# A change to a kernel

A Trainium2 kernel in raw Bass. Each change is traced through the code before it is run; then its result is given, and at the end why.

## The inputs

From the reference program:

~~~python
kernel_name = 'mk_xattn_ffn_d1_seqx_r4_502e00'
~~~

The reference program's inputs, by name, type and shape:

~~~text
x: float32 [2, 1024, 256]
ctx_1024: float32 [2, 154, 256]
mask_BxSxS2_bk0: bool [2, 1024, 154]
L0_xattn_W_attn: float32 [256, 512]
L0_ffn_gate_w: float32 [8, 256]
L0_ffn_w1: float32 [8, 256, 256]
L0_ffn_b1: float32 [8, 256]
L0_ffn_w2: float32 [8, 256, 256]
L0_ffn_b2: float32 [8, 256]
L0_ffn_w3: float32 [8, 256, 256]
L0_ffn_b3: float32 [8, 256]
L0_ffn_sw1: float32 [512, 256]
L0_ffn_sw2: float32 [512, 256]
L0_ffn_sw3: float32 [256, 512]
~~~

## The kernel

This version passes the check below.

~~~python
import numpy as np
import concourse.bass as bass
from concourse import mybir
from contextlib import ExitStack
F32 = mybir.dt.float32
BF16 = mybir.dt.bfloat16
I32 = mybir.dt.int32
U8 = mybir.dt.uint8
U32 = mybir.dt.uint32
ALU = mybir.AluOpType
ACT = mybir.ActivationFunctionType
AX = mybir.AxisListType
B, S, KEYS, D = 2, 1024, 154, 256
H, E, TOP, I = 256, 8, 2, 512
P = 128
KD = D // P
TILES = B * S // P
G = 4
GROUPS = TILES // G
GT = G * P
IC = I // P
SLOTS = TOP * TILES + E - 1
U = 3
assert SLOTS % U == 0
XR = 8
GR = 4
EPS = 1e-5
FAR = -1e30
ORDER = [("qk", 0), ("pt", 0), ("pv", 0), ("ht", 0)]
ORDER += [("qk", 1), ("s", 0, 0), ("pt", 1), ("s", 0, 1), ("pv", 1), ("s", 0, 2), ("ht", 1)]
ORDER += [("qk", 2), ("s", 0, 3), ("pt", 2), ("zo", 0), ("pv", 2), ("s", 1, 0), ("ht", 2)]
ORDER += [("qk", 3), ("s", 1, 1), ("pt", 3), ("s", 1, 2), ("pv", 3), ("s", 1, 3), ("ht", 3)]
ORDER += [("choose",), ("zo", 1), ("place",)]
ORDER += [("xs", 0), ("s", 2, 0), ("xs", 1), ("s", 2, 1), ("xs", 2), ("s", 2, 2), ("xs", 3), ("s", 2, 3)]
ORDER += [("xs", 4), ("zo", 2), ("xs", 5), ("xs", 6), ("xs", 7)]
ORDER += [("s", 3, 0), ("s", 3, 1), ("s", 3, 2), ("s", 3, 3), ("zo", 3)]
def build(nc, x_in, xt_in, ctx_in, mask_in, wa_in, wb_in, gate_in, w13_in, b13_in, w2_in, b2_in,
          sw1_in, sw2_in, sw3_in, out, xs_dram, ys_dram):
    stack = ExitStack()
    with stack:
        def sb(name, shape, dt=F32):
            return stack.enter_context(nc.sbuf_tensor(name, shape, dt))
        def ps(name, shape, dt=F32):
            return stack.enter_context(nc.psum_tensor(name, shape, dt))
        def sem(name):
            return stack.enter_context(nc.semaphore(name))
        ident = sb("ident", [P, P])
        before = sb("before", [P, P], BF16)
        ones = sb("ones", [P, P], BF16)
        expert8 = sb("expert8", [P, E])
        slot_no = sb("slot_no", [1, SLOTS])
        half = sb("half", [P, G])
        zeros = sb("zeros", [P, D])
        w13 = sb("w13", [P, E, KD, 2 * H])
        w2 = sb("w2", [P, E, KD, D])
        sw1 = sb("sw1", [P, KD, I])
        sw2 = sb("sw2", [P, KD, I])
        sw3 = sb("sw3", [P, IC, D])
        b13 = sb("b13", [P, E, 2 * H])
        b2 = sb("b2", [P, E, D])
        gate = sb("gate", [P, KD, E])
        waT = sb("waT", [P, KD, D])
        wb = sb("wb", [P, KD, D])
        wbT = sb("wbT", [P, KD, D])
        def views(name, sizes, arena=None):
            n = sum(int(np.prod(shape)) for shape in sizes.values())
            arena = arena if arena is not None else sb(name, [P, n])
            found, at = {}, 0
            for key, shape in sizes.items():
                size = int(np.prod(shape))
                ap = arena[:, at:at + size]
                if len(shape) > 1:
                    names = "abcd"[:len(shape)]
                    ap = ap.rearrange(f"p ({' '.join(names)}) -> p {' '.join(names)}", **dict(zip(names, shape)))
                found[key] = ap
                at += size
            return arena, found
        arena, early = views("arena", {
            "ctx": (B, 2, D), "ctxc": (B, 2, D), "ctxT": (B, KD, 2 * P), "ctxcT": (B, KD, 2 * P), "ew": (B, 2, D),
            "xT": (KD, 2, GT), "masked": (G, KEYS), "expd": (G, KEYS), "prob": (G, 2 * P), "probT": (2, GT)})
        _, late = views("arena", {
            "xs": (XR, D), "xin": (U, D), "xinT": (U, KD, P), "u13": (U, 2 * H), "h1": (U, H), "h1T": (U, KD, P),
            "x2": (U, D), "y": (U, D), "yg": (GR, TOP, D)}, arena)
        ctx, ctxc, ctxT, ctxcT, ew = (early[k] for k in ("ctx", "ctxc", "ctxT", "ctxcT", "ew"))
        xT, masked, expd, prob, probT = (early[k] for k in ("xT", "masked", "expd", "prob", "probT"))
        xs, xin, xinT, u13, h1, h1T, x2, y, yg = late.values()
        x = sb("x", [P, TILES, D])
        mask = sb("mask", [P, TILES, KEYS], U8)
        h = sb("h", [P, TILES, D])
        hT = sb("hT", [P, GROUPS, KD, GT])
        bstat = sb("bstat", [P, 6])
        wstat = sb("wstat", [P, 6, 6])
        wmean = sb("wmean", [P, 6, 2])
        stat = sb("stat", [P, G, 6])
        mean = sb("mean", [P, 2, G, 2])
        vare = sb("vare", [P, 2, G])
        rstd = sb("rstd", [P, 2, G])
        top = sb("top", [P, G])
        nbias = sb("nbias", [P, G])
        total = sb("total", [P, G])
        scaled = sb("scaled", [P, G])
        rinv = sb("rinv", [P, G])
        gated = sb("gated", [P, 2, GT])
        hz = sb("hz", [P, IC, GT])
        logit = sb("logit", [P, TILES, E])
        best = sb("best", [P, TOP, TILES])
        equal = sb("equal", [P, TILES, E])
        number = sb("number", [P, TILES])
        chosen = sb("chosen", [P, TOP, TILES, E])
        rest = sb("rest", [P, TILES, E])
        expl = sb("expl", [P, TILES, E])
        part = sb("part", [P, TILES, E])
        weight = sb("weight", [P, TOP, TILES])
        lsum = sb("lsum", [P, TILES])
        either = sb("either", [P, TILES + 1, E], BF16)
        count = sb("count", [P, E], I32)
        ntile = sb("ntile", [P, E], I32)
        cum = sb("cum", [P, 4, E // 2 + E])
        base = sb("base", [P, E])
        spot = sb("spot", [P, TILES, E])
        place = sb("place", [P, TOP, TILES])
        place_i = sb("place_i", [P, TOP, TILES], U32)
        ended = sb("ended", [1, SLOTS, E])
        owner_f = sb("owner_f", [1, SLOTS])
        owner = sb("owner", [1, SLOTS], I32)
        pA = ps("pA", [P, G, D])
        pT = ps("pT", [P, 2, 512])
        pZ = ps("pZ", [P, 2, 512])
        pO = ps("pO", [P, G, D])
        pU = [pA[:, 0:2, :].rearrange("p a b -> p (a b)"), pA[:, 2:4, :].rearrange("p a b -> p (a b)"), pT[:, 0, :]]
        pXT = pT[:, 1, 0:KD * P]
        pHT = pZ[:, 0, 0:KD * P]
        p2 = [pZ[:, 1, 0:D], pO[:, 0, :], pO[:, 2, :]]
        s_const = sem("s_const")
        s_sel = sem("s_sel")
        s_x = [sem(f"s_xload{g}") for g in range(GROUPS)]
        s_xT = [sem(f"s_xT{g}") for g in range(2)]
        s_ctx = sem("s_ctx")
        s_ctx0 = sem("s_ctx0")
        s_wa = sem("s_wa")
        s_mask = sem("s_mask")
        s_gate = sem("s_gate")
        s_sw = sem("s_sw")
        s_we = sem("s_we")
        s_fill = sem("s_fill")
        s_center = sem("s_center")
        s_prepT = sem("s_prepT")
        s_prepE = sem("s_prepE")
        s_ewT = sem("s_ewT")
        s_ew = sem("s_ew")
        s_var = sem("s_var")
        s_eps = sem("s_eps")
        s_rstd = sem("s_rstd")
        s_qk = sem("s_qk")
        s_masked = sem("s_masked")
        s_nbias = sem("s_nbias")
        s_exp = sem("s_exp")
        s_prob = sem("s_prob")
        s_pt = sem("s_pt")
        s_ptA = sem("s_ptA")
        s_ptD = sem("s_ptD")
        s_pv = sem("s_pv")
        s_x1 = sem("s_x1")
        s_h = sem("s_h")
        s_ht = sem("s_ht")
        s_hTa = sem("s_hTa")
        s_hTd = sem("s_hTd")
        s_lg = sem("s_lg")
        s_logit = sem("s_logit")
        s_z1 = sem("s_z1")
        s_z2 = sem("s_z2")
        s_gated = sem("s_gated")
        s_hz = sem("s_hz")
        s_zo = sem("s_zo")
        s_zadd = sem("s_zadd")
        s_lmax = sem("s_lmax")
        s_expl = sem("s_expl")
        s_either = sem("s_either")
        s_rank = sem("s_rank")
        s_owner = sem("s_owner")
        s_xs = sem("s_xs")
        s_scat = [sem(f"s_scat{i}") for i in range(XR)]
        s_xin = [sem(f"s_xin{i}") for i in range(U)]
        s_xinP = sem("s_xinP")
        s_xinT = sem("s_xinT")
        s_u = sem("s_u")
        s_u13 = sem("s_u13")
        s_h1 = sem("s_h1")
        s_h1P = sem("s_h1P")
        s_h1T = sem("s_h1T")
        s_p2 = sem("s_p2")
        s_x2 = sem("s_x2")
        s_y = sem("s_y")
        s_yout = [sem(f"s_yout{i}") for i in range(U)]
        s_yg = [sem(f"s_yg{i}") for i in range(GR)]
        s_sum = sem("s_sum")
        s_out = sem("s_out")
        s_dve = sem("s_dve")
        xT_v = xt_in.rearrange("(k p) n -> p k n", p=P)
        x_v = x_in.rearrange("(t p) d -> p t d", p=P)
        xs_v = xs_dram.rearrange("(j p) d -> j p d", p=P)
        ys_v = ys_dram.rearrange("(j p) d -> j p d", p=P)
        out_v = out.rearrange("(t p) d -> t p d", p=P)
        LAST = SLOTS // U - 1
        def need(engine, semaphore, value):
            if not isinstance(value, int) or value > 0:
                engine.wait_ge(semaphore, value)
        def over_tiles(engine, tile):
            for n in range(2):
                for s in range(U):
                    tile(n * U + s, s, n)
            with engine.Fori(2, LAST) as n:
                for s in range(U):
                    tile(n * U + s, s, n)
            for s in range(U):
                tile(LAST * U + s, s, LAST)
        def is_first(j, lag):
            return isinstance(j, int) and j < lag
        def is_last(j, lead):
            return isinstance(j, int) and j + lead >= SLOTS
        block = stack.enter_context(nc.Block())
        @block.sync
        def _(sp):
            def load_group(g):
                if g >= 2:
                    sp.wait_ge(s_pv, g - 1)
                sp.dma_start(xT[:, :, g % 2, :], xT_v[:, :, g * GT:(g + 1) * GT]).then_inc(s_xT[g % 2], 16)
                sp.dma_start(x[:, g * G:(g + 1) * G, :], x_v[:, g * G:(g + 1) * G, :]).then_inc(s_x[g], 16)
            sp.wait_ge(s_ctx0, 1)
            sp.dma_start(ctx[:, :, 0, :], ctx_in[:, 0:P, :].rearrange("b p d -> p b d")).then_inc(s_ctx, 16)
            sp.dma_start(ctx[0:KEYS - P, :, 1, :], ctx_in[:, P:KEYS, :].rearrange("b p d -> p b d")).then_inc(s_ctx, 16)
            load_group(0)
            sp.dma_start(mask[:], mask_in).then_inc(s_mask, 16)
            sp.dma_start(gate[:], gate_in).then_inc(s_gate, 16)
            load_group(1)
            sp.dma_start(sw1[:], sw1_in).then_inc(s_sw, 16)
            sp.dma_start(sw2[:], sw2_in).then_inc(s_sw, 16)
            sp.dma_start(sw3[:], sw3_in).then_inc(s_sw, 16)
            load_group(2)
            load_group(3)
            sp.wait_ge(s_const, 1)
            sp.dma_start(xs_dram.rearrange("(j p) d -> p j d", p=P),
                         zeros[:].rearrange("p (o d) -> p o d", o=1).to_broadcast([P, SLOTS, D])).then_inc(s_fill, 16)
            sp.dma_start(w13[:], w13_in).then_inc(s_we, 16)
            sp.dma_start(w2[:], w2_in).then_inc(s_we, 16)
            sp.dma_start(b13[:], b13_in.to_broadcast([P, E, 2 * H])).then_inc(s_we, 16)
            sp.dma_start(b2[:], b2_in.to_broadcast([P, E, D])).then_inc(s_we, 16)
            for i in range(XR):
                sp.wait_ge(s_scat[i], 16 * (TOP * TILES // XR))
            def load(j, s):
                sp.dma_start(xin[:, s, :], xs_v[j]).then_inc(s_xin[s], 16)
            def store(j, s):
                sp.wait_ge(s_y, j + 1)
                sp.dma_start(ys_v[j], y[:, s, :]).then_inc(s_yout[s], 16)
            for j in range(U):
                load(j, j)
            def tile(j, s, n):
                if not is_last(j, U):
                    sp.wait_ge(s_xinP, j + 1)
                    load(j + U, s)
                if not is_first(j, 2):
                    store(j - 2, (s + 1) % U)
            over_tiles(sp, tile)
            store(SLOTS - 2, U - 2)
            store(SLOTS - 1, U - 1)
            for t in range(TILES):
                sp.wait_ge(s_sum, t + 1)
                sp.dma_start(out_v[t], x[:, t, :]).then_inc(s_out, 16)
            sp.wait_ge(s_out, 16 * TILES)
        @block.gpsimd
        def _(pool):
            nc.gpsimd.memset(ctx[:], 0.0).then_inc(s_ctx0, 1)
            nc.gpsimd.memset(ident[:], 0.0).then_inc(s_sel, 1)
            nc.gpsimd.memset(ones[:], 1.0).then_inc(s_sel, 1)
            nc.gpsimd.memset(half[:], -0.5).then_inc(s_sel, 1)
            nc.gpsimd.memset(prob[:], 0.0).then_inc(s_sel, 1)
            nc.gpsimd.memset(either[:], 0.0).then_inc(s_sel, 1)
            nc.gpsimd.memset(cum[:], 0.0).then_inc(s_sel, 1)
            nc.gpsimd.iota(expert8[:], pattern=[[1, E]], base=-E, channel_multiplier=0,
                           allow_small_or_imprecise_dtypes=True).then_inc(s_sel, 1)
            nc.gpsimd.iota(slot_no[:], pattern=[[1, SLOTS]], base=0, channel_multiplier=0,
                           allow_small_or_imprecise_dtypes=True).then_inc(s_sel, 1)
            pool.wait_ge(s_sel, 8)
            nc.gpsimd.affine_select(out=ident[:], in_=ident[:], compare_op=ALU.not_equal, fill=1.0, base=0,
                                    pattern=[[-1, P]], channel_multiplier=1).then_inc(s_sel, 1)
            nc.gpsimd.affine_select(out=before[:], in_=ones[:], compare_op=ALU.is_gt, fill=0.0, base=0,
                                    pattern=[[1, P]], channel_multiplier=-1).then_inc(s_sel, 1)
            nc.gpsimd.memset(zeros[:], 0.0).then_inc(s_const, 1)
            for stage in ORDER:
                if stage[0] in ("qk", "pv"):
                    n = 2 * stage[1] + (stage[0] == "pv")
                    if n == 0:
                        pool.wait_ge(s_sel, 10)
                    pool.wait_ge(s_var, n + 1)
                    nc.gpsimd.tensor_tensor(rstd[:, n % 2, :], vare[:, n % 2, :], half[:], ALU.pow).then_inc(s_rstd, 1)
            pool.wait_ge(s_fill, 16)
            for n in range(TOP * TILES):
                t, k = n // TOP, n % TOP
                pool.wait_ge(s_xs, n + 1)
                nc.gpsimd.indirect_dma_start(
                    out=xs_dram, out_offset=bass.IndirectOffsetOnAxis(ap=place_i[:, k, t:t + 1], axis=0),
                    in_=xs[:, n % XR, :], in_offset=None).then_inc(s_scat[n % XR], 16)
            for s in range(U):
                pool.wait_ge(s_yout[s], 16 * (SLOTS // U))
            for t in range(TILES):
                if t >= GR:
                    pool.wait_ge(s_sum, t - GR + 1)
                for k in range(TOP):
                    nc.gpsimd.indirect_dma_start(
                        out=yg[:, t % GR, k, :], out_offset=None, in_=ys_dram,
                        in_offset=bass.IndirectOffsetOnAxis(ap=place_i[:, k, t:t + 1], axis=0)
                    ).then_inc(s_yg[t % GR], 16)
        @block.scalar
        def _(act):
            act.dma_start(waT[:], wa_in).then_inc(s_wa, 16)
            act.dma_start(wb[:], wb_in).then_inc(s_wa, 16)
            for n, (dst, bank) in enumerate([(ctxT[:, 0], 0), (ctxT[:, 1], 1), (ctxcT[:, 0], 0), (ctxcT[:, 1], 1), (wbT[:], 0)]):
                act.wait_ge(s_prepT, n + 1)
                nc.scalar.activation(dst.rearrange("p k n -> p (k n)"), pT[:, bank, :], ACT.Copy).then_inc(s_prepE, 1)
            for b in range(B):
                act.wait_ge(s_ewT, b + 1)
                nc.scalar.activation(ew[:, b].rearrange("p k n -> p (k n)"), pZ[:, b, :], ACT.Copy).then_inc(s_ew, 1)
            n_s = 0
            for stage in ORDER:
                name, g = stage[0], stage[1] if len(stage) > 1 else None
                if name == "qk":
                    act.wait_ge(s_nbias, g + 1)
                    if g:
                        act.wait_ge(s_prob, g)
                    for i in range(G):
                        nc.scalar.activation(expd[:, i, :], masked[:, i, :], ACT.Exp, bias=nbias[:, i:i + 1],
                                             scale=rstd[:, 0, i:i + 1], accum_out=total[:, i:i + 1]).then_inc(s_exp, 1)
                if name == "pt":
                    act.wait_ge(s_pt, g + 1)
                    if g:
                        act.wait_ge(s_pv, g)
                    nc.scalar.activation(probT[:, 0, :], pT[:, 0, :], ACT.Copy).then_inc(s_ptA, 1)
                if name == "ht":
                    act.wait_ge(s_ht, g + 1)
                    nc.scalar.activation(hT[:, g, 0, :], pT[:, 0, :], ACT.Copy).then_inc(s_hTa, 1)
                if name == "s":
                    act.wait_ge(s_z1, n_s + 1)
                    if n_s >= 2:
                        act.wait_ge(s_hz, n_s - 1)
                    nc.scalar.activation(gated[:, n_s % 2, :], pZ[:, 0, :], ACT.Silu).then_inc(s_gated, 1)
                    n_s += 1
                if name == "choose":
                    act.wait_ge(s_lmax, 1)
                    nc.scalar.activation(expl[:], part[:], ACT.Exp).then_inc(s_expl, 1)
            def xin_copy(j, s):
                act.wait_ge(s_xinP, j + 1)
                nc.scalar.activation(xinT[:, s].rearrange("p k n -> p (k n)"), pXT, ACT.Copy).then_inc(s_xinT, 1)
            xin_copy(0, 0)
            xin_copy(1, 1)
            def tile(j, s, n):
                if not is_last(j, 2):
                    xin_copy(j + 2, (s + 2) % U)
                act.wait_ge(s_u13, j + 1)
                nc.scalar.activation(h1[:, s, :], u13[:, s, 0:H], ACT.Silu).then_inc(s_h1, 1)
            over_tiles(act, tile)
        @block.tensor
        def _(pe):
            pe.wait_ge(s_sel, 10)
            pe.wait_ge(s_ctx, 32)
            def turn(dst, src):
                return nc.tensor.transpose(dst, src, ident[:])
            for n, (src, bank) in enumerate([(ctx[:, 0], 0), (ctx[:, 1], 1), (ctxc[:, 0], 0), (ctxc[:, 1], 1), (wb, 0)]):
                if n >= 2:
                    pe.wait_ge(s_prepE, n - 1)
                    pe.wait_ge(s_center, min(n - 1, 3))
                for k in range(KD):
                    for c in range(2):
                        last = turn(pT[:, bank, (2 * k + c) * P:(2 * k + c + 1) * P], src[:, c, k * P:(k + 1) * P])
                last.then_inc(s_prepT, 1)
            pe.wait_ge(s_wa, 32)
            for b in range(B):
                for c in range(2):
                    for k in range(KD):
                        last = nc.tensor.matmul(pZ[:, b, c * D:(c + 1) * D], ctxT[:, b, k, c * P:(c + 1) * P], waT[:, k, :],
                                                start=(k == 0), stop=(k == KD - 1))
                last.then_inc(s_ewT, 1)
            pe.wait_ge(s_prepE, 5)
            pe.wait_ge(s_ew, 2)
            n_s = n_z = 0
            for stage in ORDER:
                name, g = stage[0], stage[1] if len(stage) > 1 else None
                b = g // (GROUPS // B) if g is not None else None
                if name == "qk":
                    pe.wait_ge(s_xT[g % 2], 16 * (g // 2 + 1))
                    if g:
                        pe.wait_ge(s_x1, g)
                    for i in range(G):
                        for k in range(KD):
                            last = nc.tensor.matmul(pA[:, i, 0:KEYS], xT[:, k, g % 2, i * P:(i + 1) * P],
                                                    ctxcT[:, b, k, 0:KEYS], start=(k == 0), stop=(k == KD - 1))
                    last.then_inc(s_qk, 1)
                if name == "pt":
                    pe.wait_ge(s_prob, g + 1)
                    if g:
                        pe.wait_ge(s_logit, g)
                    for c in range(2):
                        for i in range(G):
                            last = turn(pT[:, c, i * P:(i + 1) * P], prob[:, i, c * P:(c + 1) * P])
                    last.then_inc(s_pt, 1)
                if name == "pv":
                    pe.wait_ge(s_ptA, g + 1)
                    pe.wait_ge(s_ptD, g + 1)
                    for i in range(G):
                        cols = slice(i * P, (i + 1) * P)
                        for k in range(KD):
                            nc.tensor.matmul(pA[:, i, :], xT[:, k, g % 2, cols], wbT[:, k, :], start=(k == 0), stop=False)
                        for c in range(2):
                            last = nc.tensor.matmul(pA[:, i, :], probT[:, c, cols], ew[:, b, c, :], start=False, stop=(c == 1))
                    last.then_inc(s_pv, 1)
                if name == "ht":
                    pe.wait_ge(s_h, g + 1)
                    for k in range(KD):
                        for i in range(G):
                            last = turn(pT[:, k, i * P:(i + 1) * P], h[:, g * G + i, k * P:(k + 1) * P])
                    last.then_inc(s_ht, 1)
                    pe.wait_ge(s_hTa, g + 1)
                    pe.wait_ge(s_hTd, g + 1)
                    if g == 0:
                        pe.wait_ge(s_gate, 16)
                    for i in range(G):
                        for k in range(KD):
                            last = nc.tensor.matmul(pT[:, 0, i * E:(i + 1) * E], hT[:, g, k, i * P:(i + 1) * P], gate[:, k, :],
                                                    start=(k == 0), stop=(k == KD - 1))
                    last.then_inc(s_lg, 1)
                if name == "s":
                    c = stage[2]
                    if n_s == 0:
                        pe.wait_ge(s_sw, 48)
                    else:
                        pe.wait_ge(s_gated, n_s)
                    for k in range(KD):
                        last = nc.tensor.matmul(pZ[:, 0, :], sw1[:, k, c * P:(c + 1) * P], hT[:, g, k, :],
                                                start=(k == 0), stop=(k == KD - 1))
                    last.then_inc(s_z1, 1)
                    if n_s:
                        pe.wait_ge(s_hz, n_s)
                    for k in range(KD):
                        last = nc.tensor.matmul(pZ[:, 1, :], sw2[:, k, c * P:(c + 1) * P], hT[:, g, k, :],
                                                start=(k == 0), stop=(k == KD - 1))
                    last.then_inc(s_z2, 1)
                    n_s += 1
                if name == "zo":
                    pe.wait_ge(s_hz, n_s)
                    if n_z:
                        pe.wait_ge(s_zadd, n_z)
                    for i in range(G):
                        for c in range(IC):
                            last = nc.tensor.matmul(pO[:, i, :], hz[:, c, i * P:(i + 1) * P], sw3[:, c, :],
                                                    start=(c == 0), stop=(c == IC - 1))
                    last.then_inc(s_zo, 1)
                    n_z += 1
                if name == "place":
                    pe.wait_ge(s_either, 1)
                    cols = (TILES + 1) * E
                    nc.tensor.matmul(pT[:, 0, 0:cols], before[:], either[:].rearrange("p t e -> p (t e)"), start=True, stop=False)
                    for d in range(1, TILES + 1):
                        last = nc.tensor.matmul(pT[:, 0, d * E:cols], ones[:],
                                                either[:, 0:TILES + 1 - d, :].rearrange("p t e -> p (t e)"),
                                                start=False, stop=(d == TILES))
                    last.then_inc(s_rank, 1)
            pe.wait_ge(s_we, 64)
            pe.wait_ge(s_owner, 1)
            pe.wait_ge(s_zadd, GROUPS)
            def owner_of(j):
                return pe.value_load(owner[0:1, bass.ds(j, 1)], min_val=0, max_val=E - 1)
            def turn_in(j, s, n):
                pe.wait_ge(s_xin[s], 16 * (n + 1))
                need(pe, s_xinT, j)
                for k in range(KD):
                    last = turn(pXT[:, k * P:(k + 1) * P], xin[:, s, k * P:(k + 1) * P])
                last.then_inc(s_xinP, 1)
            def inner(j, s):
                e = owner_of(j)
                pe.wait_ge(s_xinT, j + 1)
                need(pe, s_u13, j + 1 - U)
                for k in range(KD):
                    last = nc.tensor.matmul(pU[s], xinT[:, s, k, :], w13[:, bass.ds(e, 1), k, :], start=(k == 0), stop=(k == KD - 1))
                last.then_inc(s_u, 1)
            def turn_h1(j, s):
                pe.wait_ge(s_h1, j + 1)
                need(pe, s_h1T, j)
                for k in range(KD):
                    last = turn(pHT[:, k * P:(k + 1) * P], h1[:, s, k * P:(k + 1) * P])
                last.then_inc(s_h1P, 1)
            def outer(j, s):
                e = owner_of(j)
                pe.wait_ge(s_h1T, j + 1)
                need(pe, s_x2, j + 1 - U)
                for k in range(KD):
                    last = nc.tensor.matmul(p2[s], h1T[:, s, k, :], w2[:, bass.ds(e, 1), k, :], start=(k == 0), stop=(k == KD - 1))
                last.then_inc(s_p2, 1)
            turn_in(0, 0, 0)
            turn_in(1, 1, 0)
            def tile(j, s, n):
                inner(j, s)
                if not is_first(j, 1):
                    turn_h1(j - 1, (s + 2) % U)
                if not is_last(j, 2):
                    turn_in(j + 2, (s + 2) % U, n + (s + 2) // U)
                if not is_first(j, 2):
                    outer(j - 2, (s + 1) % U)
            over_tiles(pe, tile)
            turn_h1(SLOTS - 1, U - 1)
            outer(SLOTS - 2, U - 2)
            outer(SLOTS - 1, U - 1)
        @block.vector
        def _(dve):
            chain = [0]
            def link(ins):
                chain[0] += 1
                ins.then_inc(s_dve, 1)
                dve.wait_ge(s_dve, chain[0])
            V = nc.vector
            dve.wait_ge(s_ctx, 32)
            for n in range(4):
                link(V.bn_stats(wstat[:, n, :], ctx[:, n // 2, n % 2, :]))
            for n in range(4):
                link(V.bn_aggr(wmean[:, n, :], wstat[:, n, :]))
            for n in range(4):
                ins = V.tensor_scalar(ctxc[:, n // 2, n % 2, :], ctx[:, n // 2, n % 2, :], wmean[:, n, 0:1], None, ALU.subtract)
                if n % 2:
                    ins.then_inc(s_center, 1)
            dve.wait_ge(s_wa, 32)
            for n in range(KD):
                link(V.bn_stats(wstat[:, 4 + n, :], wb[:, n, :]))
            for n in range(KD):
                link(V.bn_aggr(wmean[:, 4 + n, :], wstat[:, 4 + n, :]))
            for n in range(KD):
                ins = V.tensor_scalar(wb[:, n, :], wb[:, n, :], wmean[:, 4 + n, 0:1], None, ALU.subtract)
            ins.then_inc(s_center, 1)
            dve.wait_ge(s_sel, 10)
            def variances(g, which):
                for i in range(G):
                    ins = V.bn_stats(stat[:, i, :], x[:, g * G + i, :])
                link(ins)
                for i in range(G):
                    ins = V.bn_aggr(mean[:, which, i, :], stat[:, i, :])
                link(ins)
                V.tensor_scalar(vare[:, which, :], mean[:, which, :, 1], EPS, None, ALU.add).then_inc(s_var, 1)
            n_s = n_z = n_x = 0
            for stage in ORDER:
                name, g = stage[0], stage[1] if len(stage) > 1 else None
                if name == "qk":
                    dve.wait_ge(s_x[g], 16)
                    variances(g, 0)
                    dve.wait_ge(s_qk, g + 1)
                    if g == 0:
                        dve.wait_ge(s_mask, 16)
                    else:
                        dve.wait_ge(s_exp, G * g)
                    link(V.scalar_tensor_tensor(masked[:], mask[:, g * G:(g + 1) * G, :], FAR, pA[:, :, 0:KEYS], ALU.mult, ALU.add))
                    link(V.tensor_reduce(top[:], masked[:], AX.X, ALU.max))
                    dve.wait_ge(s_rstd, 2 * g + 1)
                    V.scalar_tensor_tensor(nbias[:], top[:], -1.0, rstd[:, 0, :], ALU.mult, ALU.mult).then_inc(s_nbias, 1)
                    dve.wait_ge(s_exp, G * (g + 1))
                    link(V.tensor_tensor(scaled[:], total[:], rstd[:, 0, :], ALU.mult))
                    link(V.reciprocal(rinv[:], scaled[:]))
                    if g:
                        dve.wait_ge(s_pt, g)
                    for i in range(G):
                        ins = V.tensor_scalar(prob[:, i, 0:KEYS], expd[:, i, :], rinv[:, i:i + 1], None, ALU.mult)
                    ins.then_inc(s_prob, 1)
                if name == "pt":
                    dve.wait_ge(s_pt, g + 1)
                    if g:
                        dve.wait_ge(s_pv, g)
                    V.tensor_copy(probT[:, 1, :], pT[:, 1, :]).then_inc(s_ptD, 1)
                if name == "pv":
                    dve.wait_ge(s_pv, g + 1)
                    for i in range(G):
                        t = g * G + i
                        ins = V.scalar_tensor_tensor(x[:, t, :], pA[:, i, :], rstd[:, 0, i:i + 1], x[:, t, :], ALU.mult, ALU.add)
                    ins.then_inc(s_x1, 1)
                    dve.wait_ge(s_x1, g + 1)
                    variances(g, 1)
                    dve.wait_ge(s_rstd, 2 * g + 2)
                    for i in range(G):
                        t = g * G + i
                        ins = V.tensor_scalar(h[:, t, :], x[:, t, :], mean[:, 1, i, 0:1], rstd[:, 1, i:i + 1], ALU.subtract, ALU.mult)
                    ins.then_inc(s_h, 1)
                if name == "ht":
                    dve.wait_ge(s_ht, g + 1)
                    V.tensor_copy(hT[:, g, 1, :], pT[:, 1, :]).then_inc(s_hTd, 1)
                    dve.wait_ge(s_lg, g + 1)
                    V.tensor_copy(logit[:, g * G:(g + 1) * G, :].rearrange("p t e -> p (t e)"), pT[:, 0, 0:G * E]).then_inc(s_logit, 1)
                if name == "s":
                    c = stage[2]
                    dve.wait_ge(s_z2, n_s + 1)
                    dve.wait_ge(s_gated, n_s + 1)
                    if c == 0 and n_z:
                        dve.wait_ge(s_zo, n_z)
                    V.tensor_tensor(hz[:, c, :], gated[:, n_s % 2, :], pZ[:, 1, :], ALU.mult).then_inc(s_hz, 1)
                    n_s += 1
                if name == "zo":
                    dve.wait_ge(s_zo, n_z + 1)
                    for i in range(0, G, 2):
                        t = g * G + i
                        ins = V.tensor_tensor(x[:, t:t + 2, :], pO[:, i:i + 2, :], x[:, t:t + 2, :], ALU.add)
                    ins.then_inc(s_zadd, 1)
                    n_z += 1
                if name == "choose":
                    def spread(ap):
                        return ap.rearrange("p (t o) -> p t o", o=1).to_broadcast([P, TILES, E])
                    numbers = expert8[:].rearrange("p (o e) -> p o e", o=1).to_broadcast([P, TILES, E])
                    def pick(k, src):
                        link(V.tensor_reduce(best[:, k, :], src, AX.X, ALU.max))
                        link(V.tensor_tensor(equal[:], src, spread(best[:, k, :]), ALU.is_equal))
                        link(V.tensor_tensor(equal[:], equal[:], numbers, ALU.mult))
                        link(V.tensor_reduce(number[:], equal[:], AX.X, ALU.min))
                        link(V.tensor_tensor(chosen[:, k], numbers, spread(number[:]), ALU.is_equal))
                    dve.wait_ge(s_logit, GROUPS)
                    pick(0, logit[:])
                    link(V.scalar_tensor_tensor(rest[:], chosen[:, 0], FAR, logit[:], ALU.mult, ALU.add))
                    pick(1, rest[:])
                    V.tensor_tensor(either[:, 0:TILES, :], chosen[:, 0], chosen[:, 1], ALU.add).then_inc(s_either, 1)
                    V.tensor_tensor(part[:], logit[:], spread(best[:, 0, :]), ALU.subtract).then_inc(s_lmax, 1)
                    dve.wait_ge(s_expl, 1)
                    link(V.tensor_reduce(lsum[:], expl[:], AX.X, ALU.add))
                    link(V.reciprocal(weight[:, 0, :], lsum[:]))
                    link(V.tensor_tensor(rest[:], expl[:], chosen[:, 1], ALU.mult))
                    link(V.tensor_reduce(lsum[:], rest[:], AX.X, ALU.add))
                    link(V.tensor_tensor(weight[:, 1, :], lsum[:], weight[:, 0, :], ALU.mult))
                if name == "place":
                    dve.wait_ge(s_rank, 1)
                    ranks = pT[:, 0, 0:TILES * E].rearrange("p (t e) -> p t e", e=E)
                    link(V.tensor_scalar(count[:], pT[:, 0, TILES * E:(TILES + 1) * E], float(P - 1), None, ALU.add))
                    link(V.tensor_scalar(ntile[:], count[:], P.bit_length() - 1, None, ALU.logical_shift_right))
                    lo = E // 2
                    link(V.tensor_copy(cum[:, 0, lo:], ntile[:]))
                    for n, d in enumerate((1, 2, 4)):
                        link(V.tensor_tensor(cum[:, n + 1, lo:], cum[:, n, lo:], cum[:, n, lo - d:lo - d + E], ALU.add))
                    link(V.tensor_tensor(base[:], cum[:, 3, lo:], cum[:, 0, lo:], ALU.subtract))
                    link(V.scalar_tensor_tensor(spot[:], base[:].rearrange("p (o e) -> p o e", o=1).to_broadcast([P, TILES, E]),
                                                float(P), ranks, ALU.mult, ALU.add))
                    for k in range(TOP):
                        link(V.tensor_tensor(rest[:], spot[:], chosen[:, k], ALU.mult))
                        link(V.tensor_reduce(place[:, k, :], rest[:], AX.X, ALU.add))
                    link(V.tensor_copy(place_i[:], place[:]))
                    link(V.tensor_tensor(ended[:], cum[0:1, 3, lo:].rearrange("p (o e) -> p o e", o=1).to_broadcast([1, SLOTS, E]),
                                         slot_no[:].rearrange("p (j o) -> p j o", o=1).to_broadcast([1, SLOTS, E]), ALU.is_le))
                    link(V.tensor_reduce(owner_f[:], ended[:], AX.X, ALU.add))
                    V.tensor_scalar(owner[:], owner_f[:], float(E - 1), None, ALU.min).then_inc(s_owner, 1)
                if name == "xs":
                    for n in range(4 * g, 4 * g + 4):
                        t, k = n // TOP, n % TOP
                        if n >= XR:
                            dve.wait_ge(s_scat[n % XR], 16 * (n // XR))
                        V.tensor_scalar(xs[:, n % XR, :], h[:, t, :], weight[:, k, t:t + 1], None, ALU.mult).then_inc(s_xs, 1)
            dve.wait_ge(s_we, 64)
            dve.wait_ge(s_owner, 1)
            def owner_of(j):
                return dve.value_load(owner[0:1, bass.ds(j, 1)], min_val=0, max_val=E - 1)
            def add_b13(j, s):
                e = owner_of(j)
                dve.wait_ge(s_u, j + 1)
                need(dve, s_h1, j + 1 - U)
                need(dve, s_y, j + 1 - U)
                V.tensor_tensor(u13[:, s, :], pU[s], b13[:, bass.ds(e, 1), :].rearrange("p o n -> p (o n)"), ALU.add).then_inc(s_u13, 1)
            def h1_copy(j, s):
                dve.wait_ge(s_h1P, j + 1)
                V.tensor_copy(h1T[:, s].rearrange("p k n -> p (k n)"), pHT).then_inc(s_h1T, 1)
            def result(j, s, n):
                e = owner_of(j)
                dve.wait_ge(s_p2, j + 1)
                V.tensor_tensor(x2[:, s, :], p2[s], b2[:, bass.ds(e, 1), :].rearrange("p o n -> p (o n)"), ALU.add).then_inc(s_x2, 1)
                need(dve, s_yout[s], 16 * n)
                dve.wait_ge(s_x2, j + 1)
                V.tensor_tensor(y[:, s, :], x2[:, s, :], u13[:, s, H:2 * H], ALU.mult).then_inc(s_y, 1)
            def tile(j, s, n):
                add_b13(j, s)
                if not is_first(j, 1):
                    h1_copy(j - 1, (s + 2) % U)
                if not is_first(j, 2):
                    result(j - 2, (s + 1) % U, n if s == 2 else n - 1)
            over_tiles(dve, tile)
            h1_copy(SLOTS - 1, U - 1)
            result(SLOTS - 2, U - 2, LAST)
            result(SLOTS - 1, U - 1, LAST)
            for t in range(TILES):
                dve.wait_ge(s_yg[t % GR], 16 * TOP * (t // GR + 1))
                link(V.tensor_tensor(x[:, t, :], x[:, t, :], yg[:, t % GR, 0, :], ALU.add))
                V.tensor_tensor(x[:, t, :], x[:, t, :], yg[:, t % GR, 1, :], ALU.add).then_inc(s_sum, 1)
def kernel(x, ctx_1024, mask_BxSxS2_bk0, L0_xattn_W_attn, L0_ffn_gate_w, L0_ffn_w1, L0_ffn_b1, L0_ffn_w2, L0_ffn_b2,
           L0_ffn_w3, L0_ffn_b3, L0_ffn_sw1, L0_ffn_sw2, L0_ffn_sw3):
    import concourse.bacc as bacc
    from concourse.bass_utils import run_bass_kernel_spmd
    def chunks(w):
        w = np.asarray(w)
        w = w.reshape(*w.shape[:-2], w.shape[-2] // P, P, w.shape[-1])
        return np.ascontiguousarray(np.moveaxis(w, -2, 0))
    def T(w):
        return np.swapaxes(np.asarray(w), -1, -2)
    flat = np.asarray(x).reshape(B * S, D)
    arrays = {
        "x": flat,
        "xt": T(flat),
        "ctx": ctx_1024,
        "mask": np.moveaxis(np.asarray(mask_BxSxS2_bk0).reshape(TILES, P, KEYS), 1, 0),
        "wa": chunks(T(L0_xattn_W_attn)[:D]),
        "wb": chunks(np.asarray(L0_xattn_W_attn)[:, D:]),
        "gate": chunks(T(L0_ffn_gate_w)),
        "w13": chunks(np.concatenate([T(L0_ffn_w1), T(L0_ffn_w3)], axis=-1)),
        "b13": np.concatenate([np.asarray(L0_ffn_b1), np.asarray(L0_ffn_b3)], axis=-1)[None],
        "w2": chunks(T(L0_ffn_w2)),
        "b2": np.asarray(L0_ffn_b2)[None],
        "sw1": chunks(T(L0_ffn_sw1)),
        "sw2": chunks(T(L0_ffn_sw2)),
        "sw3": chunks(T(L0_ffn_sw3)),
    }
    nc = bacc.Bacc("TRN2", target_bir_lowering=False, num_devices=1)
    args, given = [], {}
    for name, a in arrays.items():
        a = np.ascontiguousarray(a)
        given[f"in_{name}"] = a
        args.append(nc.dram_tensor(f"in_{name}", a.shape, mybir.dt.from_np(a.dtype), kind="ExternalInput").ap())
    out = nc.dram_tensor("out", (B * S, D), F32, kind="ExternalOutput").ap()
    xs_dram = nc.dram_tensor("xs_sorted", (SLOTS * P, D), F32, kind="Internal").ap()
    ys_dram = nc.dram_tensor("ys_sorted", (SLOTS * P, D), F32, kind="Internal").ap()
    build(nc, *args, out, xs_dram, ys_dram)
    r = run_bass_kernel_spmd(nc, [given], core_ids=[0])
    return r.results[0]["out"].reshape(B, S, D)
~~~

## The check

Each version is built for the chip and then run in the instruction-level simulator with its race detector on. The run must end, and the outputs must be finite and agree with the reference within bounds. A version can fail by a data race, a semaphore race, a deadlock, NaN or inf, wrong values, a read of memory that it has not written, or a refusal by the build. The simulator fills memory that was never written with NaN and refuses most reads of bytes that still belong to an earlier tile. The race detector takes semaphore waits and drains, with what follows from them, as order. Queue order serves between TensorE's matmuls and transposes, except in the row-tile case below; on another engine it does not order a compute instruction's write after an earlier compute instruction's read, whatever the distance. It also counts as data races, when nothing orders them, two engines on one PSUM bank and 32-partition quadrant, reads included; two matmuls from different row tiles of one tiling mode into one bank and quadrant; and two Pool instructions in which different Q7 cores both read or both write the same 16 partitions, the cores being counted from each operand's start partition. A wait on an engine's compute instruction covers its earlier compute instructions. Most reads of SBUF or PSUM bytes last written under another tensor's name are refused, padding included.

## Change 1, to the kernel above

~~~diff
--- before.py
+++ after.py
@@ -23,7 +23,8 @@
 U = 3
 assert SLOTS % U == 0
 XR = 8
-GR = 4
+XW = D + 1
+NOWHERE = 1e6
 EPS = 1e-5
 FAR = -1e30
 ORDER = [("qk", 0), ("pt", 0), ("pv", 0), ("ht", 0)]
@@ -50,7 +51,9 @@
         expert8 = sb("expert8", [P, E])
         slot_no = sb("slot_no", [1, SLOTS])
         half = sb("half", [P, G])
-        zeros = sb("zeros", [P, D])
+        padding = sb("padding", [P, XW])
+        place_out = sb("place_out", [P, TILES, TOP])
+        index = sb("index", [P, SLOTS], U32)
         w13 = sb("w13", [P, E, KD, 2 * H])
         w2 = sb("w2", [P, E, KD, D])
         sw1 = sb("sw1", [P, KD, I])
@@ -79,11 +82,11 @@
             "ctx": (B, 2, D), "ctxc": (B, 2, D), "ctxT": (B, KD, 2 * P), "ctxcT": (B, KD, 2 * P), "ew": (B, 2, D),
             "xT": (KD, 2, GT), "masked": (G, KEYS), "expd": (G, KEYS), "prob": (G, 2 * P), "probT": (2, GT)})
         _, late = views("arena", {
-            "xs": (XR, D), "xin": (U, D), "xinT": (U, KD, P), "u13": (U, 2 * H), "h1": (U, H), "h1T": (U, KD, P),
-            "x2": (U, D), "y": (U, D), "yg": (GR, TOP, D)}, arena)
+            "xs": (XR, XW), "xin": (U, XW), "xinT": (U, KD, P), "u13": (U, 2 * H), "h1": (U, H), "h1T": (U, KD, P),
+            "x2": (U, D), "y": (U, D)}, arena)
         ctx, ctxc, ctxT, ctxcT, ew = (early[k] for k in ("ctx", "ctxc", "ctxT", "ctxcT", "ew"))
         xT, masked, expd, prob, probT = (early[k] for k in ("xT", "masked", "expd", "prob", "probT"))
-        xs, xin, xinT, u13, h1, h1T, x2, y, yg = late.values()
+        xs, xin, xinT, u13, h1, h1T, x2, y = late.values()
         x = sb("x", [P, TILES, D])
         mask = sb("mask", [P, TILES, KEYS], U8)
         h = sb("h", [P, TILES, D])
@@ -192,14 +195,18 @@
         s_x2 = sem("s_x2")
         s_y = sem("s_y")
         s_yout = [sem(f"s_yout{i}") for i in range(U)]
-        s_yg = [sem(f"s_yg{i}") for i in range(GR)]
+        s_yg = [sem(f"s_yg{t}") for t in range(TILES)]
+        s_index = sem("s_index")
+        s_half = sem("s_half")
         s_sum = sem("s_sum")
         s_out = sem("s_out")
         s_dve = sem("s_dve")
         xT_v = xt_in.rearrange("(k p) n -> p k n", p=P)
         x_v = x_in.rearrange("(t p) d -> p t d", p=P)
         xs_v = xs_dram.rearrange("(j p) d -> j p d", p=P)
-        ys_v = ys_dram.rearrange("(j p) d -> j p d", p=P)
+        ys_v = ys_dram.rearrange("(t p k) d -> t p (k d)", p=P, k=TOP)
+        yg = [h[:, 2 * t:2 * t + 2, :].rearrange("p k d -> p (k d)") for t in range(TILES // 2)]
+        yg += [hT[:, g, k, :] for g in range(GROUPS) for k in range(KD)]
         out_v = out.rearrange("(t p) d -> t p d", p=P)
         LAST = SLOTS // U - 1
         def need(engine, semaphore, value):
@@ -238,9 +245,9 @@
             sp.dma_start(sw3[:], sw3_in).then_inc(s_sw, 16)
             load_group(2)
             load_group(3)
-            sp.wait_ge(s_const, 1)
+            sp.wait_ge(s_const, 2)
             sp.dma_start(xs_dram.rearrange("(j p) d -> p j d", p=P),
-                         zeros[:].rearrange("p (o d) -> p o d", o=1).to_broadcast([P, SLOTS, D])).then_inc(s_fill, 16)
+                         padding[:].rearrange("p (o d) -> p o d", o=1).to_broadcast([P, SLOTS, XW])).then_inc(s_fill, 16)
             sp.dma_start(w13[:], w13_in).then_inc(s_we, 16)
             sp.dma_start(w2[:], w2_in).then_inc(s_we, 16)
             sp.dma_start(b13[:], b13_in.to_broadcast([P, E, 2 * H])).then_inc(s_we, 16)
@@ -249,20 +256,18 @@
                 sp.wait_ge(s_scat[i], 16 * (TOP * TILES // XR))
             def load(j, s):
                 sp.dma_start(xin[:, s, :], xs_v[j]).then_inc(s_xin[s], 16)
-            def store(j, s):
-                sp.wait_ge(s_y, j + 1)
-                sp.dma_start(ys_v[j], y[:, s, :]).then_inc(s_yout[s], 16)
             for j in range(U):
                 load(j, j)
             def tile(j, s, n):
                 if not is_last(j, U):
                     sp.wait_ge(s_xinP, j + 1)
+                    sp.wait_ge(s_index, j + 1)
                     load(j + U, s)
-                if not is_first(j, 2):
-                    store(j - 2, (s + 1) % U)
             over_tiles(sp, tile)
-            store(SLOTS - 2, U - 2)
-            store(SLOTS - 1, U - 1)
+            for s in range(U):
+                sp.wait_ge(s_yout[s], 16 * (SLOTS // U))
+            for t in range(TILES):
+                sp.dma_start(yg[t], ys_v[t]).then_inc(s_yg[t], 16)
             for t in range(TILES):
                 sp.wait_ge(s_sum, t + 1)
                 sp.dma_start(out_v[t], x[:, t, :]).then_inc(s_out, 16)
@@ -285,7 +290,10 @@
                                     pattern=[[-1, P]], channel_multiplier=1).then_inc(s_sel, 1)
             nc.gpsimd.affine_select(out=before[:], in_=ones[:], compare_op=ALU.is_gt, fill=0.0, base=0,
                                     pattern=[[1, P]], channel_multiplier=-1).then_inc(s_sel, 1)
-            nc.gpsimd.memset(zeros[:], 0.0).then_inc(s_const, 1)
+            nc.gpsimd.memset(padding[:, 0:D], 0.0).then_inc(s_const, 1)
+            nc.gpsimd.memset(padding[:, D:XW], NOWHERE).then_inc(s_const, 1)
+            nc.gpsimd.iota(place_out[:], pattern=[[P * TOP, TILES], [1, TOP]], base=0, channel_multiplier=TOP,
+                           allow_small_or_imprecise_dtypes=True).then_inc(s_const, 1)
             for stage in ORDER:
                 if stage[0] in ("qk", "pv"):
                     n = 2 * stage[1] + (stage[0] == "pv")
@@ -300,16 +308,15 @@
                 nc.gpsimd.indirect_dma_start(
                     out=xs_dram, out_offset=bass.IndirectOffsetOnAxis(ap=place_i[:, k, t:t + 1], axis=0),
                     in_=xs[:, n % XR, :], in_offset=None).then_inc(s_scat[n % XR], 16)
-            for s in range(U):
-                pool.wait_ge(s_yout[s], 16 * (SLOTS // U))
-            for t in range(TILES):
-                if t >= GR:
-                    pool.wait_ge(s_sum, t - GR + 1)
-                for k in range(TOP):
-                    nc.gpsimd.indirect_dma_start(
-                        out=yg[:, t % GR, k, :], out_offset=None, in_=ys_dram,
-                        in_offset=bass.IndirectOffsetOnAxis(ap=place_i[:, k, t:t + 1], axis=0)
-                    ).then_inc(s_yg[t % GR], 16)
+            bound = pool.to_reg(TOP * B * S - 1)
+            def scatter(j, s):
+                pool.wait_ge(s_index, j + 1)
+                pool.wait_ge(s_y, j + 1)
+                nc.gpsimd.indirect_dma_start(
+                    out=ys_dram, out_offset=bass.IndirectOffsetOnAxis(ap=index[:, j:j + 1], axis=0),
+                    in_=y[:, s, :], in_offset=None, bounds_check=bound, oob_is_err=False).then_inc(s_yout[s], 16)
+            for j in range(SLOTS):
+                scatter(j, j % U)
         @block.scalar
         def _(act):
             act.dma_start(waT[:], wa_in).then_inc(s_wa, 16)
@@ -350,6 +357,7 @@
             def xin_copy(j, s):
                 act.wait_ge(s_xinP, j + 1)
                 nc.scalar.activation(xinT[:, s].rearrange("p k n -> p (k n)"), pXT, ACT.Copy).then_inc(s_xinT, 1)
+                nc.scalar.activation(index[:, bass.ds(j, 1)], xin[:, s, D:XW], ACT.Copy).then_inc(s_index, 1)
             xin_copy(0, 0)
             xin_copy(1, 1)
             def tile(j, s, n):
@@ -534,6 +542,7 @@
                 ins = V.tensor_scalar(wb[:, n, :], wb[:, n, :], wmean[:, 4 + n, 0:1], None, ALU.subtract)
             ins.then_inc(s_center, 1)
             dve.wait_ge(s_sel, 10)
+            dve.wait_ge(s_const, 3)
             def variances(g, which):
                 for i in range(G):
                     ins = V.bn_stats(stat[:, i, :], x[:, g * G + i, :])
@@ -650,7 +659,8 @@
                         t, k = n // TOP, n % TOP
                         if n >= XR:
                             dve.wait_ge(s_scat[n % XR], 16 * (n // XR))
-                        V.tensor_scalar(xs[:, n % XR, :], h[:, t, :], weight[:, k, t:t + 1], None, ALU.mult).then_inc(s_xs, 1)
+                        V.tensor_copy(xs[:, n % XR, D:XW], place_out[:, t, k:k + 1])
+                        V.tensor_scalar(xs[:, n % XR, 0:D], h[:, t, :], weight[:, k, t:t + 1], None, ALU.mult).then_inc(s_xs, 1)
             dve.wait_ge(s_we, 64)
             dve.wait_ge(s_owner, 1)
             def owner_of(j):
@@ -681,10 +691,16 @@
             h1_copy(SLOTS - 1, U - 1)
             result(SLOTS - 2, U - 2, LAST)
             result(SLOTS - 1, U - 1, LAST)
+            def add(t, k, done):
+                V.tensor_tensor(x[:, t, :], x[:, t, :], yg[t][:, k * D:(k + 1) * D], ALU.add).then_inc(done, 1)
             for t in range(TILES):
-                dve.wait_ge(s_yg[t % GR], 16 * TOP * (t // GR + 1))
-                link(V.tensor_tensor(x[:, t, :], x[:, t, :], yg[:, t % GR, 0, :], ALU.add))
-                V.tensor_tensor(x[:, t, :], x[:, t, :], yg[:, t % GR, 1, :], ALU.add).then_inc(s_sum, 1)
+                dve.wait_ge(s_yg[t], 16)
+                add(t, 0, s_half)
+                if t:
+                    dve.wait_ge(s_half, t)
+                    add(t - 1, 1, s_sum)
+            dve.wait_ge(s_half, TILES)
+            add(TILES - 1, 1, s_sum)
 def kernel(x, ctx_1024, mask_BxSxS2_bk0, L0_xattn_W_attn, L0_ffn_gate_w, L0_ffn_w1, L0_ffn_b1, L0_ffn_w2, L0_ffn_b2,
            L0_ffn_w3, L0_ffn_b3, L0_ffn_sw1, L0_ffn_sw2, L0_ffn_sw3):
     import concourse.bacc as bacc
@@ -719,8 +735,8 @@
         given[f"in_{name}"] = a
         args.append(nc.dram_tensor(f"in_{name}", a.shape, mybir.dt.from_np(a.dtype), kind="ExternalInput").ap())
     out = nc.dram_tensor("out", (B * S, D), F32, kind="ExternalOutput").ap()
-    xs_dram = nc.dram_tensor("xs_sorted", (SLOTS * P, D), F32, kind="Internal").ap()
-    ys_dram = nc.dram_tensor("ys_sorted", (SLOTS * P, D), F32, kind="Internal").ap()
+    xs_dram = nc.dram_tensor("xs_sorted", (SLOTS * P, XW), F32, kind="Internal").ap()
+    ys_dram = nc.dram_tensor("ys_tokens", (B * S * TOP, D), F32, kind="Internal").ap()
     build(nc, *args, out, xs_dram, ys_dram)
     r = run_bass_kernel_spmd(nc, [given], core_ids=[0])
     return r.results[0]["out"].reshape(B, S, D)
~~~

### Trace

1. Hunks in order.
 - Constants: `GR` goes; `XW = 257` and `NOWHERE = 1e6` arrive.
 - SBUF: `zeros` becomes `padding` [P,257]; `place_out` [P,16,2] and `index` [P,39] U32 are new.
 - Late arena: `xs` and `xin` rows widen to 257, and `yg` leaves.
 - Semaphores: `s_yg` becomes 16 semaphores; `s_index` and `s_half` are new.
 - Views: `ys_v` becomes [t, p, (k d)]; `yg` becomes views of `h` and `hT`.
 - SP: the fill waits for `s_const` 2; stores go; loads also wait on `s_index`; 16 plain loads of `yg` follow all `s_yout`.
 - Pool: two memsets and an iota on `s_const`; gathers become 39 bounded scatters.
 - ACT: writes one `index` column per slot.
 - DVE: waits for `s_const` 3, copies `place_out` into `xs`, and has a new final add.
 - DRAM: `xs_sorted` is 257 wide; `ys_tokens` has 4096 rows.

2. Space. The larger old items per partition are w13 32768, w2 16384, sw1 to sw3 12288, b13 and b2 24576, gate 64, wa/wb/wbT 6144, arena 41792, x 16384, mask 2464, h and hT 32768, gated and hz 12288. Constants are 2252, small statistics 520, routing tensors 6856. That sums to 207548 bytes. Growth is 4 + 128 + 156 = 288, giving 207836 against about 212,800, about 4.9 KiB spare. Rounding each tensor to 32 bytes adds under 1 KiB across the small tensors, so it fits.

3. Arena layout. Early views take 10448 floats and still set the size. Late views now end at 2056 (xs), 2827 (xin), 3595 (xinT), 5131 (u13), 5899 (h1), 6667 (h1T), 7435 (x2), 8203 (y). All fit, under one tensor name. Shifted overlaps:
 - `xs` reaches 8 floats into `ctxT`. Its last readers are the `ew` matmuls, and DVE has since met `dve.wait_ge(s_rank, 1)`, a later PE instruction.
 - `u13` reaches 11 floats into `xT`, last read in pv 3; the wait on `s_u` covers that.
 - `y` reaches into `expd`, written by ACT and read by DVE for `prob`. DVE's `s_prob` passes to PE, and PE's later signals return to DVE, so these are ordered too.

4. Do the token numbers come out right? The iota gives 256t + k + 2p, which is 2(128t + p) + k. The maximum is 15·256 + 1 + 254 = 4095, equal to `bound = TOP*B*S - 1`. `ys_v` splits rows as (t p k), so `ys_v[t]` at partition p holds both choices of token 128t + p, side by side. The numbers agree.

5. `place_out` and `padding` readiness. Pool increments `s_const` from the first memset, the second memset, then the iota. SP needs 2 (both pieces of `padding`), DVE needs 3. One engine makes all three increments in order, so neither wait can be met by a different set. All three operands start at partition 0, so every Q7 core keeps its own 16 partitions. Pool reaches them after only its own `s_sel` wait, so DVE's new wait cannot block Pool.

6. The `xs` copy carries no semaphore. Is it complete when Pool scatters? The next DVE instruction, on disjoint columns 0:256, increments `s_xs`, and a wait on an engine's compute instruction covers its earlier compute instructions. For n = 8, `s_scat[0]` ≥ 16 precedes both writes; for n = 31, `s_scat[7]` ≥ 48 does. Source and destination are both SBUF fp32 [P,1], legal for VectorE.

7. xs_dram contents. The fill writes 39·128 rows of zeros ending in 1e6, and Pool waits on `s_fill` before its 32 scatters of full 257-float rows. Hence every row has a defined last float. SP loads slots only after each `s_scat[i]` reaches 64 (16·32/8).

8. `xin` reuse. ACT now reads `xin[:, s, D:XW]` after `s_xinP` j+1, which follows PE's wait on `s_xin[s]`, so the data has landed. SP's load j+3 waits on `s_xinP` j+1 and `s_index` j+1, which covers both readers. First trip j=0: load 3 waits for 1 and 1. Middle n=5, s=1, j=16: load 19 waits for 17 and 17. j=35: load 38 waits for 36. The last three trips load nothing. ACT does `xin_copy(0)` and `(1)` before its loop and needs no store from SP, so no cycle forms here.

9. `index` columns. In the loop j+2 runs from 8 to 37; the tail adds 38 and skips two. So 39 increments land in columns 0 to 38, each written once. Copy to U32 of integers up to 4095 and of 1e6 is exact in fp32. The output is SBUF, so the PSUM write-dtype rule does not apply.

10. Scatter j. Pool waits for `s_index` j+1 and `s_y` j+1, covering both the index column and `y[:, s]`. Padding rows hold 1e6 > 4095 and are dropped under `oob_is_err=False`; 1e6·1024 bytes stays below 2^31. Real rows name distinct destinations across all slots, so the Trainium skill's requirement of unique scatter indices in its DMA rules holds for the rows that land. The internals of `to_reg` and the bounds check are not printed, so the verdict does not rest on them.

11. `y` reuse. DVE's `need(dve, s_yout[s], 16 * n)` still gates. For slot 3, n=1, it wants 16 on `s_yout[0]`, given by scatter 0. For slot 38, n=12, it wants 192, twelve scatters. So only one scatter per semaphore is in flight. Could Pool be stuck earlier? Its `xs` scatters depend on DVE's `xs` stage, which waits only on `s_scat`; then scatter 0 needs slot 0 alone. No cycle.

12. Final load. SP waits for 16·13 on each `s_yout`, so all 4096 rows are landed, and each (token, k) has a place among the 39 slots. No row read is unwritten.

13. Are `h` and `hT` still needed when overwritten? DVE's `xs` reads of `h` and PE's `ht`, `s` and gate reads all precede instructions feeding `s_y`, hence `s_yout`, hence SP. The eight pairs of `h` tiles and eight `hT[:, g, k, :]` each hold 512 floats, all disjoint. Each load has its own semaphore, waited at 16.

14. Final add. t=0: add(0,0) makes `s_half` 1. t=1: add(1,0), wait 1, add(0,1). t=15: add(15,0), wait 15, add(14,1). After the loop comes a wait for 16, then add(15,1). Each second add follows its first by a semaphore, as the VectorE read-after-write warning demands. `s_sum` rises in tile order, so SP's `t + 1` means tile t is complete.

15. Leftovers. No remaining line uses `GR` or `zeros`. The removed gather's wait on `s_sum` protected a four-deep ring that no longer exists. About 14 more semaphores stay below the 256 on the core, of which some are reserved.

16. Weighing: no fault survived. The riskiest access is the bounded scatter with its `index` column, closed by `pool.wait_ge(s_index, j + 1)` and by `bound`; next is the overwrite of `h`/`hT`, closed by the three `s_yout` waits. The forecast is a pass, with residual doubt about the unprinted bounds-check path.

Verdict before the run: it passes the check (chance of passing: 82 in 100).

### Result

The version passed the check.

## Why change 1 passed

A near version deadlocked:

~~~text
DeadlockException: Deadlock detected!
simulate(): machine quiescent with 18 timeline(s) still parked — deadlock:
  core 0 I-1183: parked on SemWait { wait: SyncWait { sync_type: semaphore, id: 167, ant_name: Some("s_h1"), wait_mode: sem_ge_imm, wait_value: Some(2), wait_reg: None }, receive_overhead_ns: 12 }
  core 0 I-2378: parked on SemWait { wait: SyncWait { sync_type: semaphore, id: 168, ant_name: Some("s_h1P"), wait_mode: sem_ge_imm, wait_value: Some(2), wait_reg: None }, receive_overhead_ns: 7 }
[cut]
~~~

From that version to this one:

~~~diff
--- before.py
+++ after.py
@@ -54,5 +54,5 @@
         padding = sb("padding", [P, XW])
         place_out = sb("place_out", [P, TILES, TOP])
-        index = sb("index", [P, U], U32)
+        index = sb("index", [P, SLOTS], U32)
         w13 = sb("w13", [P, E, KD, 2 * H])
         w2 = sb("w2", [P, E, KD, D])
@@ -309,16 +309,13 @@
                     out=xs_dram, out_offset=bass.IndirectOffsetOnAxis(ap=place_i[:, k, t:t + 1], axis=0),
                     in_=xs[:, n % XR, :], in_offset=None).then_inc(s_scat[n % XR], 16)
+            bound = pool.to_reg(TOP * B * S - 1)
             def scatter(j, s):
+                pool.wait_ge(s_index, j + 1)
                 pool.wait_ge(s_y, j + 1)
-                pool.wait_ge(s_fill, 16)
                 nc.gpsimd.indirect_dma_start(
-                    out=ys_dram, out_offset=bass.IndirectOffsetOnAxis(ap=index[:, s:s + 1], axis=0),
-                    in_=y[:, s, :], in_offset=None, bounds_check=TOP * B * S - 1, oob_is_err=False).then_inc(s_yout[s], 16)
-            def tile(j, s, n):
-                if not is_first(j, 2):
-                    scatter(j - 2, (s + 1) % U)
-            over_tiles(pool, tile)
-            scatter(SLOTS - 2, U - 2)
-            scatter(SLOTS - 1, U - 1)
+                    out=ys_dram, out_offset=bass.IndirectOffsetOnAxis(ap=index[:, j:j + 1], axis=0),
+                    in_=y[:, s, :], in_offset=None, bounds_check=bound, oob_is_err=False).then_inc(s_yout[s], 16)
+            for j in range(SLOTS):
+                scatter(j, j % U)
         @block.scalar
         def _(act):
@@ -358,14 +355,13 @@
                     act.wait_ge(s_lmax, 1)
                     nc.scalar.activation(expl[:], part[:], ACT.Exp).then_inc(s_expl, 1)
-            def xin_copy(j, s, n):
+            def xin_copy(j, s):
                 act.wait_ge(s_xinP, j + 1)
                 nc.scalar.activation(xinT[:, s].rearrange("p k n -> p (k n)"), pXT, ACT.Copy).then_inc(s_xinT, 1)
-                need(act, s_yout[s], 16 * n)
-                nc.scalar.activation(index[:, s:s + 1], xin[:, s, D:XW], ACT.Copy).then_inc(s_index, 1)
-            xin_copy(0, 0, 0)
-            xin_copy(1, 1, 0)
+                nc.scalar.activation(index[:, bass.ds(j, 1)], xin[:, s, D:XW], ACT.Copy).then_inc(s_index, 1)
+            xin_copy(0, 0)
+            xin_copy(1, 1)
             def tile(j, s, n):
                 if not is_last(j, 2):
-                    xin_copy(j + 2, (s + 2) % U, n + (s + 2) // U)
+                    xin_copy(j + 2, (s + 2) % U)
                 act.wait_ge(s_u13, j + 1)
                 nc.scalar.activation(h1[:, s, :], u13[:, s, 0:H], ACT.Silu).then_inc(s_h1, 1)
~~~

The easiest place to break is `xin_copy` on ACT, since it now also fills `index` and sits in front of the SiLU that feeds `h1`. It holds because `index` has `SLOTS` columns and each is written once by `index[:, bass.ds(j, 1)]`. ACT therefore never needs a scatter to finish before reusing a column.

The near version had only `U` columns, so it needed `need(act, s_yout[s], 16 * n)`. In tile 1 ACT calls `xin_copy(3, 0, 1)` and waits for `s_yout[0]` to reach 16, which is scatter 0. That scatter waits for `s_y` 1, from `result(0)`. DVE issues `result(0)` in tile 2, after `h1_copy(1)`, which waits for `s_h1P` 2. PE's `turn_h1(1)` waits for `s_h1` 2, and the SiLU for slot 1 stands behind ACT's blocked wait. The two printed parked waits, `s_h1` at 2 and `s_h1P` at 2, are two links of this cycle. The ACT and Pool links are read from the code, because the message is cut.

The deciding rule comes from the code: each engine's program holds later instructions behind an unmet wait. Pool now orders its read of a column by `pool.wait_ge(s_index, j + 1)`.

On a chip. No chip run of this version is shown, and a pass in the simulator leaves that open.

The trace in hindsight. The forecast was right. Steps 8 and 9 decided it: ACT waits on no store, and each `index` column is written once. The trace did not name a ring of columns with a reuse wait as the danger.

Step 11 is false in "scatter 0 needs slot 0 alone": `result(0)` follows `add_b13(2)` and `h1_copy(1)` on DVE, so scatter 0 also needs progress on slots 1 and 2. Its finding of no cycle still holds, as ACT does not wait on `s_yout`.

The space total of 207836 bytes and the other counts recompute as stated. Step 10 is also false in "the verdict does not rest on them": the padding rows are harmless only if the bounds check drops them, and step 16 keeps that doubt. The pass settles it for the simulator.

To carry over. When a ring buffer's reuse wait is placed on an engine that also feeds the stages before the awaited completion, follow the awaited result through every engine's issue order. Here one column per slot removed the wait and with it the cycle.
